# A change to a kernel

A Trainium2 kernel in raw Bass. Each change is traced through the code before it is run; then its result is given, and at the end why.

## The inputs

From the reference program:

~~~python
kernel_name = 'mk_adaln_ffn_d2_seqx_r8_590d56'
~~~

The reference program's inputs, by name, type and shape:

~~~text
x: float32 [16, 128, 256]
cond_2048: float32 [16, 256]
L0_cond_Wq: float32 [128, 128]
L0_cond_Wo: float32 [128, 128]
L0_ffn_lut: float32 [16]
L0_ffn_gate_idx: int32 [688, 256]
L0_ffn_up_idx: int32 [688, 256]
L0_ffn_down_idx: int32 [256, 688]
L1_cond_W_emb: float32 [256, 512]
L1_cond_b_emb: float32 [512]
L1_cond_g_norm: float32 [256]
L1_cond_W_qkv: float32 [256, 768]
L1_cond_g_q: float32 [16]
L1_cond_g_k: float32 [16]
L1_cond_W_out: float32 [256, 256]
L1_ffn_Wr: float32 [256, 4]
L1_ffn_br: float32 [4]
L1_ffn_Wg: float32 [4, 256, 1024]
L1_ffn_Wu: float32 [4, 256, 1024]
L1_ffn_Wd: float32 [4, 1024, 256]
~~~

## The kernel

This version passes the check below. Parts that the changes do not touch are left out, as marked.

~~~python
from contextlib import ExitStack
import numpy as np
import concourse.bass as bass
from concourse import mybir
F32 = mybir.dt.float32
BF16 = mybir.dt.bfloat16
I32 = mybir.dt.int32
ALU = mybir.AluOpType
ACT = mybir.ActivationFunctionType
AX = mybir.AxisListType
P = 128
B, D, T = 16, 128, 256
KT = T // P
H0, DK0 = 8, 16
PAIRS = H0 // 2
# ... lines 16 to 22 left out
E, FF = 4, 1024
# ... lines 24 to 29 left out
REST = ROW - T
# ... lines 31 to 33 left out
LG = 8
LPC = 512 // (2 * LG)
LCOLS = LPC * LG
LUSED = 2 * GCOLS + MT * T
# ... lines 38 to 45 stand in the diff
NEWTON = 3
C_V = C_ROWS + SLOTS
C_G = C_V + 1
C_R = C_G + LG
C_T = C_R + P
C_BV = C_T + 1
C_N = C_BV + B
def constants():
    c = np.zeros((P, C_N), np.float32)
    p = np.arange(P)
# ... lines 56 to 64 stand in the diff
    c[:, C_R:C_R + P] = np.arange(P)
    c[:, C_T] = p
    c[:, C_BV:C_BV + B] = P * (np.arange(B) - B)
    return c
def program(nc, x, cond, condT, consts, wqT, woT, lut, idx_all, w_emb, b_emb, g_norm, w_qkv, g_q, g_k,
            w_out, w_outT, w_r, b_r, w_all, out, tok_x, tok_r, idx_low):
    with ExitStack() as ctx:
        def sb(name, shape, dt=F32):
            return ctx.enter_context(nc.sbuf_tensor(name, shape, dt))
        def sem(name):
            return ctx.enter_context(nc.semaphore(name))
        PA, PB, PC, PD = (ctx.enter_context(nc.psum_tensor(n, [P, 1024], F32)) for n in ("PA", "PB", "PC", "PD"))
        cst = sb("cst", [P, C_N])
        ident = cst[:, C_ID:C_ID + P]
        identb = sb("identb", [P, P], BF16)
        ones = sb("ones", [P, P])
        ck = sb("ck", [P, KT, B])
        rows = sb("rows", [P, B, ROW])
        HALF = E * KT * FF
        arena = sb("arena", [P, 3 * HALF])
        at = [0]
        def f32(*shape):
            n = int(np.prod(shape))
            v = arena[:, at[0]:at[0] + n]
            at[0] += n
            return v
        def bf(*shape):
            n = int(np.prod(shape)) // 2
            v = arena[:, at[0]:at[0] + n].bitcast(BF16)
            at[0] += n
            return v
        w_parts = arena[:].bitcast(BF16)
        all_hi, all_lo = w_parts[:, 0:3 * HALF], w_parts[:, 3 * HALF:6 * HALF]
        (wg_hi, wu_hi, wd_hi), (wg_lo, wu_lo, wd_lo) = ([v[:, k * HALF:(k + 1) * HALF] for k in range(3)]
                                                        for v in (all_hi, all_lo))
        PIECE = 3 * HALF // B
# ... lines 101 to 107 stand in the diff
        at_w0 = at[0]
        w0t = bf(2, WCOLS).rearrange("p (h c) -> p h c", h=2)
        w0_hi, w0_lo = w0t[:, 0, :], w0t[:, 1, :]
        idx = arena[:, at_w0:at_w0 + WCOLS].bitcast(I32)
        idxb = arena[:, at_c:at_c + WCOLS // 2].bitcast(BF16)
        at_lookup = at[0]
# ... lines 114 to 120 stand in the diff
        assert max(at[0], at_hot) <= 3 * HALF
        def w0(w, which, kt, m):
            o = which * GCOLS + kt * INTER + m * P
            return w[:, o:o + P]
# ... lines 125 to 131 left out
        def part(shape, dt=F32):
            n = int(np.prod(shape[1:])) * (1 if dt == F32 else 2) // (1 if dt == F32 else 4)
            v = small[:, small_at[0]:small_at[0] + n]
            small_at[0] += n
            assert small_at[0] <= SMALL
            if dt != F32:
                v = v.bitcast(dt)
            names = "abcd"[:len(shape) - 1]
            if len(names) == 1:
# ... lines 141 to 154 stand in the diff
        mcol = part([P, KT, PAIRS, P], BF16)
        probs = sb("probs", [P, 4, 1024])
        vu = sb("vu", [P, 2, KT, H0, HS])
        cq = part([P, 2 * T])
        cn = part([P, T])
        wst = sb("wst", [P, 3, FF])
        rden = sb("rden", [P, 2 * T // HS])
# ... lines 162 to 171 left out
        wqkv = sb("wqkv", [P, KT, 3 * T])
# ... lines 173 to 204 left out
        ex = sb("ex", [P, B, E])
# ... lines 206 to 211 left out
        place = sb("place", [P, B, E])
# ... lines 213 to 216 left out
        pad = wst[0:1, 2, 0:REST]
# ... lines 218 to 222 left out
        xin = part([P, 2, T])
        xres = part([P, 2, REST])
        asel = part([P, B, P], BF16)
        eq = part([P, B, SLOTS])
        gs, hh = probs[:, 0, :], probs[:, 1, :]
        hT_hi, hT_lo = (probs[:, 2, n * 512:(n + 1) * 512].bitcast(BF16) for n in range(2))
        xT_hi, xT_lo = (probs[:, 3, n * T:(n + 1) * T].bitcast(BF16).rearrange("p (n t) -> p n t", n=2) for n in range(2))
        yo = probs[:, 3, 512:1024].rearrange("p (n t) -> p n t", n=2)
        S = {}
# ... lines 232 to 240 stand in the diff
            "ssq", "rstd", "nwx", "xr", "xt3", "xnT", "qkv", "sq", "raw", "mean", "ms", "nw", "qkn", "qg", "h4", "l4",
            "qT", "qTe", "kTe", "s3", "e3", "v1", "c3", "cq1", "rd3", "on", "oT", "t3", "te3", "lg",
            "wst00", "wst10", "wst20", "wst01", "wst11", "wst21", "wsh0", "wsh1", "wsl0", "wsl1", "wsl2",
            "rv", "r", "rx", "rp", "te", "slot", "rows", "asel", "bsel", "inv", "tokn",
            "xld0", "xld1", "res0", "res1", "tT", "th", "tl", "gu", "gs", "uu", "hm", "hT", "hTh", "hTl", "y", "yo", "so0", "so1")
        def unless_first(engine, semaphore, count):
            if not (isinstance(count, int) and count <= 0):
                engine.wait_ge(semaphore, count)
        def hot_rows(c):
            return idx_low[:, bass.ds(c * LHOT, LHOT)].unsqueeze(1).broadcast_to([LG, LUT, LHOT])
        block = ctx.enter_context(nc.Block())
        LAST = B - 1
        U = B // 2
        @block.sync
        def _(sp):
            def load_x(b, par):
# ... lines 257 to 267 stand in the diff
            sp.dma_start(idx, idx_all.rearrange("g (v c) -> (g v) c", v=LUT)).then_inc(S["idx"], 16)
            sp.dma_start(xall[:, 2:4], x[2:4].rearrange("b d t -> d b t")).then_inc(S["x_mid"], 16)
            load_mask(2, 0)
            load_mask(3, 1)
            sp.dma_start(wo1[:], woT).then_inc(S["wo1"], 16)
            sp.dma_start(xall[:, 4:B], x[4:B].rearrange("b d t -> d b t")).then_inc(S["x_rest"], 16)
            load_x(0, 0)
            load_x(1, 1)
            def load_next(i, par, mask=True):
                if mask:
                    load_mask(i + 3, 1 - par)
                sp.wait_ge(S["v"], i)
                load_x(i + 1, 1 - par)
            with sp.Fori(1, U - 1) as u:
# ... lines 282 to 285 left out
            sp.wait_ge(S["x1"], B)
            sp.wait_ge(S["pad"], 32)
            sp.dma_start(tok_r[0:TOK, 0:T].rearrange("(b p) t -> p b t", p=P), rows[:, :, T:2 * T]).then_inc(S["keep"], 16)
            def keep_tokens(b):
                sp.wait_ge(S["te3"], b + 1)
                sp.dma_start(tok_x[bass.ds(b * P, P), :], rows[:, bass.ds(b, 1), 0:T].rearrange("p b t -> p (b t)")
                             ).then_inc(S["kept"], 16)
            def weight_pieces(u, par):
                for n in range(3):
                    if not (isinstance(u, int) and u < 2):
                        sp.wait_ge(S[f"wsl{n}"], u - 1)
# ... lines 297 to 309 left out
            sp.wait_ge(S["rows"], 1)
            sp.dma_start(tok_r[0:TOK, T:REST].rearrange("(b p) t -> p b t", p=P), rows[:, :, 2 * T:ROW], allow_slow_non_contiguous=True).then_inc(S["wkept"], 16)
        @block.gpsimd
        def _(pool):
            nc.gpsimd.memset(ones[:], 1.0).then_inc(S["ones"], 1)
            nc.gpsimd.memset(wz[:], 0.0).then_inc(S["ones"], 1)
            nc.gpsimd.memset(pad, 0.0).then_inc(S["ones"], 1)
            def context_parts(b):
                pool.wait_ge(S["c"], b + 1)
                o = bass.ds(b * P, P)
                c32 = c_out.rearrange("p (k t) -> p k t", k=KT)
                nc.gpsimd.tensor_tensor(c_hi[:, :, o], c32, wz[:].unsqueeze(2).broadcast_to([P, KT, P]), ALU.add
                                        ).then_inc(S["ch"], 1)
                pool.wait_ge(S["ch"], b + 1)
                nc.gpsimd.tensor_tensor(c_lo[:, :, o], c32, c_hi[:, :, o], ALU.subtract).then_inc(S["cl"], 1)
            def projected(b, par, half):
# ... lines 326 to 331 stand in the diff
                    projected(i + 2, par, half)
                if before:
                    context_parts(i - 2)
            pool.wait_ge(S["x"], 16)
            projected(0, 0, 0)
            projected(1, 1, 0)
            nc.gpsimd.memset(vu[:], 1.0).then_inc(S["ones"], 1)
            pool.wait_ge(S["idx"], 16)
            nc.gpsimd.tensor_copy(idxb, idx).then_inc(S["idxc"], 1)
            pool.wait_ge(S["idxc"], 1)
            pool.dma_start(idx_low.rearrange("g (v c) -> (g v) c", v=LUT), idxb).then_inc(S["idxs"], 16)
            pool.wait_ge(S["x_mid"], 16)
# ... lines 344 to 350 stand in the diff
            pool.wait_ge(S["x_rest"], 16)
            body(2, 0, 2)
            with pool.Fori(1, U - 2) as u:
                body(2 * u + 1, 1, u + 1)
                body(2 * u + 2, 0, u + 2)
            body(LAST - 2, 1, U - 1)
            for dst, src in ((wemb[:], w_emb.rearrange("(k p) n -> p k n", p=P)), (bemb[:], b_emb), (gnorm[:], g_norm),
                             (gqk[:, 0, :], g_q.broadcast_to([P, DK1])), (gqk[:, 1, :], g_k.broadcast_to([P, DK1])),
                             (w2[:, :, 0:T], w_out.rearrange("(k p) n -> p k n", p=P)),
                             (w2T[:], w_outT.rearrange("(k p) n -> p k n", p=P)),
                             (wr[:], w_r.rearrange("(k p) n -> p k n", p=P)), (br[:], b_r.broadcast_to([P, E]))):
                pool.dma_start(dst, src).then_inc(S["small3"], 16)
            pool.dma_start(wqkv[:], w_qkv.rearrange("(k p) n -> p k n", p=P)).then_inc(S["wqkv"], 16)
            body(LAST - 1, 0, 0, after=False)
            body(LAST, 1, 0, after=False)
            context_parts(LAST - 1)
            context_parts(LAST)
            pool.wait_ge(S["ones"], 4)
            pool.dma_start(tok_x[TOK:TOK + 1, :], pad[:, 0:T]).then_inc(S["pad"], 16)
            pool.dma_start(tok_r[TOK:TOK + 1, :], pad).then_inc(S["pad"], 16)
# ... lines 371 to 381 left out
            def gather_in(j):
                if j >= 2:
                    pool.wait_ge(S["tT"], j - 1)
                pool.indirect_dma_start(xin[:, j % 2, :], None, tok_x,
                                        bass.IndirectOffsetOnAxis(ap=tokn[:, j:j + 1], axis=0)).then_inc(S[f"xld{j % 2}"], 16)
            def gather_rest(j):
                if j >= 2:
                    pool.wait_ge(S["yo"], j - 1)
                pool.indirect_dma_start(xres[:, j % 2, :], None, tok_r,
                                        bass.IndirectOffsetOnAxis(ap=tokn[:, j:j + 1], axis=0)).then_inc(S[f"res{j % 2}"], 16)
# ... lines 392 to 396 left out
            pool.wait_ge(S["pad"], 32)
            pool.wait_ge(S["kept"], 16 * B)
# ... lines 399 to 401 left out
            pool.wait_ge(S["keep"], 16)
            pool.wait_ge(S["wkept"], 16)
# ... lines 404 to 414 left out
        @block.scalar
        def _(act):
            act.dma_start(ck[:], condT).then_inc(S["ck"], 16)
# ... lines 418 to 435 stand in the diff
                    act.wait_ge(S["ctx"], b - 1)
                nc.scalar.copy(vu[:, par, :, :, 0:DK0], PD[:, 0:T].rearrange("p (k h d) -> p k h d", k=KT, h=H0)
                               ).then_inc(S["vu"], 1)
            def exps(b, c, s):
                unless_first(act, S["ctx"], b)
                act.wait_ge(S["st"], 8 * b + 2 * c + (1 - s) + 1)
                o = slice(s * 512, (s + 1) * 512)
                nc.scalar.activation(probs[:, c, o], PC[:, o], ACT.Exp, scale=SCALE0).then_inc(S["ex"], 1)
            def context_out(b):
                act.wait_ge(S["wo"], b + 1)
                unless_first(act, S["cl"], b)
                nc.scalar.copy(c_out, PD[:, T:2 * T]).then_inc(S["c"], 1)
            def looked_up(c):
                act.wait_ge(S["lmm"], c + 1)
                nc.scalar.copy(w0t[:, :, bass.ds(c * LCOLS, LCOLS)], PD[:, 512:1024].rearrange("p (h c) -> p h c", h=2)
                               ).then_inc(S["w0"], 1)
            def load_hot(c, par):
# ... lines 453 to 471 stand in the diff
                exps(i - 1, 2, 0)
                exps(i - 1, 3, 1)
                if before:
                    looked_up(i - 2)
                exps(i - 1, 3, 0)
                if after:
                    stacks(i + 1, 1 - par, 1)
            body(1, 1, before=False)
            body(2, 0)
            with act.Fori(1, U - 1) as u:
                body(2 * u + 1, 1)
                body(2 * u + 2, 0)
            body(LAST, 1, after=False)
# ... lines 485 to 498 left out
            def sum_squares(b):
# ... lines 500 to 502 left out
                nc.scalar.activation(sqx[:].unsqueeze(1), rows[:, bass.ds(b, 1), T:2 * T], ACT.Square,
                                     scale=T ** -0.5, accum_out=ssq[:, bass.ds(b, 1)]).then_inc(S["ssq"], 1)
            def gate_chunk(c, before=True):
                for m in range(MT):
# ... lines 507 to 519 left out
                    nc.scalar.copy(h_hi[0:n, m, :], hf[0:n, m % 2, :]).then_inc(S["hh"], 1)
# ... lines 521 to 530 left out
            def modulated(b):
# ... lines 532 to 534 left out
                for kt in range(KT):
                    nc.scalar.activation(xnT[:, kt, :], PB[:, 512 + kt * P:512 + (kt + 1) * P], ACT.Identity,
                                         scale=gcol[:, kt, bass.ds(b, 1)], bias=scol[:, kt, bass.ds(b, 1)]).then_inc(S["xnT"], 1)
            def squares(b):
                act.wait_ge(S["qkv"], 2 * b + 1)
                unless_first(act, S["mean"], b)
                nc.scalar.activation(sq, PB[:, 0:512], ACT.Square, scale=DK1 ** -0.5).then_inc(S["sq"], 1)
                unless_first(act, S["qkn"], 2 * b)
                nc.scalar.copy(qk_raw.rearrange("p a h d -> p (a h d)"), PB[:, 0:512]).then_inc(S["raw"], 1)
# ... lines 544 to 549 left out
            def high_parts(b):
# ... lines 551 to 553 left out
                nc.scalar.copy(q4[:, :, 0:2, :], qk[:, 0].unsqueeze(2).broadcast_to([P, H1, 2, DK1])).then_inc(S["h4"], 1)
                act.wait_ge(S["qkn"], 2 * b + 2)
                nc.scalar.copy(k4[:, :, 0::2, :], qk[:, 1].unsqueeze(2).broadcast_to([P, H1, 2, DK1])).then_inc(S["h4"], 1)
# ... lines 557 to 562 left out
            def qT_out(b):
                act.wait_ge(S["qT"], 2 * b + 1)
                unless_first(act, S["s3"], 2 * b)
                nc.scalar.copy(qT, PC[:, 0:512].bitcast(BF16)).then_inc(S["qTe"], 1)
            def result(b):
                act.wait_ge(S["t3"], b + 1)
                fixed()
                nc.scalar.copy(rows[:, bass.ds(b, 1), 0:T], PD[:, 512:512 + T].unsqueeze(1)).then_inc(S["te3"], 1)
# ... lines 571 to 606 left out
            nc.scalar.activation(ex[:], ex[:], ACT.Exp).then_inc(S["rx"], 1)
            def x_high(j, par):
                act.wait_ge(S["tT"], j + 1)
                nc.scalar.copy(xT_hi[:, par, :], PD[:, 0:T]).then_inc(S["th"], 1)
            def gate(j):
                act.wait_ge(S["gu"], j + 1)
                unless_first(act, S["hm"], j)
                nc.scalar.activation(gs, PA[:], ACT.Silu).then_inc(S["gs"], 1)
            def h_high(j):
                act.wait_ge(S["hT"], j + 1)
                unless_first(act, S["y"], j)
                nc.scalar.copy(hT_hi, PC[:]).then_inc(S["hTh"], 1)
# ... lines 619 to 630 left out
                tile(2 * u + 2, 0)
            for j in range(SLOTS - 2 + (SLOTS % 2 == 0), SLOTS):
                tile(j, j % 2, j + 1 < SLOTS)
            h_high(SLOTS - 1)
# ... lines 635 to 657 stand in the diff
                for kt in range(KT):
# ... lines 659 to 665 stand in the diff
                    ins = mm(PB[:, s * 512 + qt * T:s * 512 + (qt + 1) * T],
                             qs[r, par, c * T + qt * P:c * T + (qt + 1) * P], ks[r, par, c * T:(c + 1) * T],
                             start=True, stop=True)
                ins.then_inc(S["sa"], 1)
            def scores_T(b, par, c, s):
                pp, kt = c // KT, c % KT
                pe.wait_ge(S["q2"], b + 1)
                unless_first(pe, S["ex"], 8 * b + 2 * c + (1 - s) - 1)
                r = slice(64 * s, 64 * s + 64)
                for n in range(2):
                    pr = 2 * pp + n
                    ins = mm(PC[:, s * 512 + n * T:s * 512 + (n + 1) * T],
                             ks[r, par, pr * T + kt * P:pr * T + (kt + 1) * P], qs[r, par, pr * T:(pr + 1) * T],
                             start=True, stop=True)
                ins.then_inc(S["st"], 1)
            def contexts(b, par, pp):
                pe.wait_ge(S["vu"], b + 1)
                unless_first(pe, S["c"], b)
                pe.wait_ge(S["ex"], 8 * b + 4 * pp + 4)
# ... lines 685 to 690 left out
                if pp == 1:
                    ins.then_inc(S["ctx"], 1)
            def look_up(c, par, parts=range(4)):
                if 0 in parts:
                    pe.wait_ge(S["onehot"], c + 1)
                    pe.wait_ge(S["q2"], min(c + 2, B) if isinstance(c, int) else c + 2)
                    if isinstance(c, int) and c >= LAST:
                        pe.wait_ge(S["w0"], c)
                bank = PD[:, 512:1024].rearrange("p (h c) -> p h c", h=2)
                for j in range(parts[0] * LPC // 4, (parts[-1] + 1) * LPC // 4):
                    ins = mm(bank[:, :, j * LG:(j + 1) * LG], hot[:, par, j * P:(j + 1) * P],
                             lutw[:].rearrange("p h g -> p (h g)"), start=True, stop=True)
                if 3 in parts:
                    ins.then_inc(S["lmm"], 1)
            def max_rows(b):
                pe.wait_ge(S["mc"], 3 * b + 3)
                unless_first(pe, S["w0"], b - 1)
                M = PD[:, 512:1024].bitcast(BF16)
                for pr in range(PAIRS):
                    for qt in range(KT):
                        ins = pe.transpose(M[:, pr * T + qt * P:pr * T + (qt + 1) * P], mcol[:, qt, pr, :], identb[:])
                ins.then_inc(S["mt"], 1)
            def outputs0(b):
                pe.wait_ge(S["ct"], b + 1)
                pe.wait_ge(S["vu"], min(b + 2, B) if isinstance(b, int) else b + 2)
# ... lines 716 to 727 stand in the diff
            def body(i, par, half, before=True, after=True):
                other = 1 - par
                def pair(c, s):
                    scores(i, par, c, s)
# ... lines 732 to 764 stand in the diff
            pe.wait_ge(S["lutw"], 2)
            pe.wait_ge(S["wo1"], 16)
            body(2, 0, 0)
            with pe.Fori(1, U - 1) as u:
                body(2 * u + 1, 1, u)
                body(2 * u + 2, 0, u)
            body(LAST, 1, U - 1, after=False)
            for c in range(4):
                for s in range(2):
                    scores_T(LAST, 1, c, 1 - s)
                if c == 0:
                    project_v(LAST, 1, U - 1)
                    look_up(LAST - 1, 0)
# ... lines 778 to 784 left out
            def norm_and_router():
                pe.wait_ge(S["small3"], 16 * 9)
                pe.wait_ge(S["ck"], 16)
                pe.wait_ge(S["ex"], 8 * B)
# ... lines 789 to 841 left out
            pe.wait_ge(S["wqkv"], 16)
# ... lines 843 to 868 left out
            def scores1(b, c):
# ... lines 870 to 872 left out
                for s in range(2):
                    r = slice(64 * s, 64 * s + 64)
                    for n in range(4):
                        pr = 4 * c + n
# ... lines 877 to 927 left out
            mm(PB[:, 0:B * E], ones[:], flat, start=True, stop=True).then_inc(S["rp"], 1)
# ... lines 929 to 937 left out
            def tile_in(j, half, par):
                pe.wait_ge(S[f"xld{par}"], 16 * (half + 1))
# ... lines 940 to 974 left out
            def tile(j, half, par, more=True):
# ... lines 976 to 978 left out
                if more:
                    tile_in(j + 1, half + par, 1 - par)
                down(j - 1, expert_of(j - 1))
            tile_in(0, 0, 0)
            gate_up(0, 0, expert_of(0), PA, wg_hi, wg_lo, "gs", "gu")
# ... lines 984 to 991 left out
                tile(j, j // 2, j % 2, j + 1 < SLOTS)
            turn_h(SLOTS - 1)
            down(SLOTS - 1, expert_of(SLOTS - 1))
# ... lines 995 to 1010 stand in the diff
            def table():
                dve.wait_ge(S["lut"], 16)
                v.tensor_copy(lutw[:, 0, 0:1], lutc[:, 0:1]).then_inc(S["lutl"], 1)
                dve.wait_ge(S["lutl"], 1)
                v.tensor_tensor(lutc[:, 1:2], lutc[:, 0:1], lutw[:, 0, 0:1], ALU.subtract).then_inc(S["lutl"], 1)
                dve.wait_ge(S["lutl"], 2)
                for h in range(2):
                    v.tensor_scalar(lutw[:, h, :], cst[:, C_G:C_G + LG], lutc[:, h:h + 1], None, ALU.mult
                                    ).then_inc(S["lutw"], 1)
            def one_hot(c, par, half):
                if isinstance(c, int) and c < 2:
                    dve.wait_ge(S[f"hot_first{c}"], 16)
                else:
# ... lines 1024 to 1036 stand in the diff
                    unless_first(dve, S["mc"], 3 * b)
                v.tensor_reduce(nmax[:, c, s, :], PB[:, s * 512:(s + 1) * 512].rearrange("p (a k) -> p a k", k=T),
                                AX.X, ALU.max, negate=True).then_inc(S["max"], 1)
            def max_columns(b):
                dve.wait_ge(S["max"], 8 * b + 8)
                unless_first(dve, S["mt"], b)
                cols = mcol.rearrange("p q r (s m) -> p r s q m", s=2)
                v.tensor_copy(cols[:, :, :, :, ROW_MAX], nmax[:]).then_inc(S["mc"], 1)
                dve.wait_ge(S["mc"], 3 * b + 1)
                v.tensor_tensor(cols[:, :, :, :, ROW_MAX_LOW], nmax[:], cols[:, :, :, :, ROW_MAX], ALU.subtract).then_inc(S["mc"], 1)
                v.tensor_copy(mcol[:, :, :, ROW_ABSENT::64].rearrange("p q r s -> p q (r s)"),
                              nbig[:, :, bass.ds(b, 1)].broadcast_to([P, KT, 2 * PAIRS])).then_inc(S["mc"], 1)
            def add_max(b, par):
                dve.wait_ge(S["mt"], b + 1)
                v.tensor_tensor(qs[:, par, :], PD[:, 512:1024].bitcast(BF16), qs[:, par, :], ALU.add).then_inc(S["q2"], 1)
            def normalise(b, step):
                if step == 0:
                    dve.wait_ge(S["ctx"], b + 1)
                    v.transpose(cq, PD[:, 0:2 * T]).then_inc(S["cq"], 1)
                elif step == 1:
                    dve.wait_ge(S["cq"], b + 1)
                    v.reciprocal(rden[:], cq.rearrange("p (n d) -> p n d", d=HS)[:, :, DK0]).then_inc(S["rd"], 1)
                elif step == 2:
                    dve.wait_ge(S["rd"], b + 1)
                    v.tensor_tensor(cn.rearrange("p (n s d) -> p s n d", s=2, d=DK0),
                                    cq.rearrange("p (s n d) -> p s n d", s=2, d=HS)[:, :, :, 0:DK0],
                                    rden[:].rearrange("p (s n) -> p s n", s=2).unsqueeze(3).broadcast_to([P, 2, T // HS, DK0]),
                                    ALU.mult).then_inc(S["cn"], 1)
                else:
# ... lines 1066 to 1072 stand in the diff
                if before:
                    normalise(i - 2, 1)
                    normalise(i - 2, 2)
# ... lines 1076 to 1088 stand in the diff
                max_columns(i)
# ... lines 1090 to 1102 stand in the diff
            body(2, 0, 0)
            with dve.Fori(1, U - 1) as u:
                body(2 * u + 1, 1, u)
                body(2 * u + 2, 0, u)
            body(LAST, 1, U - 1, after=False)
# ... lines 1108 to 1113 left out
            dve.wait_ge(S["small3"], 16 * 9)
            for kt in range(KT):
                v.tensor_tensor(w2[:, kt, kt * P:(kt + 1) * P], w2[:, kt, kt * P:(kt + 1) * P], ident, ALU.add
                                ).then_inc(S["w2a"], 1)
                v.tensor_tensor(w2T[:, kt, kt * P:(kt + 1) * P], w2T[:, kt, kt * P:(kt + 1) * P], ident, ALU.add
                                ).then_inc(S["w2a"], 1)
            v.tensor_tensor(gg[:], gqk[:, 0], gqk[:, 1], ALU.mult).then_inc(S["gg"], 1)
# ... lines 1121 to 1123 left out
            v.tensor_scalar(gb[:], gb[:], -(DK1 ** 0.5), None, ALU.mult).then_inc(S["gb"], 1)
            dve.wait_ge(S["emb"], 1)
            for kt in range(KT):
                v.tensor_scalar(gcol[:, kt, :], PC[:, kt * B:(kt + 1) * B], bemb[:, kt:kt + 1], 1.0, ALU.add, ALU.add
                                ).then_inc(S["gcol"], 1)
                v.tensor_scalar(scol[:, kt, :], PC[:, (KT + kt) * B:(KT + kt + 1) * B], bemb[:, KT + kt:KT + kt + 1], None,
                                ALU.add).then_inc(S["gcol"], 1)
            dve.wait_ge(S["gcol"], 4)
            for kt in range(KT):
                v.tensor_scalar(gcol[:, kt, :], gcol[:, kt, :], gnorm[:, kt:kt + 1], None, ALU.mult).then_inc(S["gcol"], 1)
# ... lines 1134 to 1136 left out
            def hidden_chunk(c):
                for m in range(MT):
# ... lines 1139 to 1145 left out
                    v.tensor_tensor(hf[0:n, m % 2, :], PB[0:n, (m % 2) * 512:(m % 2 + 1) * 512], sil[0:n, m % 2, :],
                                    ALU.mult).then_inc(S["hf"], 1)
                    dve.wait_ge(S["hh"], k + 1)
                    v.tensor_tensor(h_lo[0:n, m, :], hf[0:n, m % 2, :], h_hi[0:n, m, :], ALU.subtract).then_inc(S["hl"], 1)
                dve.wait_ge(S["dn"], MT * c + MT)
                for t in range(TPC):
                    b = TPC * c + t
                    v.tensor_tensor(rows[:, bass.ds(b, 1), T:2 * T],
                                    (PC, PD)[t // 2][:, (t % 2) * 512:(t % 2) * 512 + T].unsqueeze(1),
                                    xall[:, bass.ds(b, 1), :], ALU.add).then_inc(S["x1"], 1)
# ... lines 1156 to 1169 left out
            v.tensor_scalar(ssq[:], ssq[:], EPS, None, ALU.add).then_inc(S["nwx"], 1)
# ... lines 1171 to 1187 left out
            def mean_squares(b):
                dve.wait_ge(S["sq"], b + 1)
                v.tensor_reduce(ms[:], sq.rearrange("p (h d) -> p h d", d=DK1), AX.X, ALU.add).then_inc(S["mean"], 1)
                dve.wait_ge(S["mean"], b + 1)
                v.tensor_scalar(ms[:], ms[:], EPS, None, ALU.add).then_inc(S["ms"], 1)
# ... lines 1193 to 1220 left out
            def low_parts(b):
                dve.wait_ge(S["h4"], 2 * b + 1)
                v.tensor_tensor(q4[:, :, 2:4, :], qk[:, 0].unsqueeze(2).broadcast_to([P, H1, 2, DK1]), q4[:, :, 0:2, :],
                                ALU.subtract).then_inc(S["l4"], 1)
                dve.wait_ge(S["h4"], 2 * b + 2)
                v.tensor_tensor(k4[:, :, 1::2, :], qk[:, 1].unsqueeze(2).broadcast_to([P, H1, 2, DK1]), k4[:, :, 0::2, :],
                                ALU.subtract).then_inc(S["l4"], 1)
            def contexts_by_token(b):
                dve.wait_ge(S["c3"], b + 1)
                v.transpose(cq1, PD[:, 0:H1 * HS]).then_inc(S["cq1"], 1)
            def denominators(b):
                dve.wait_ge(S["cq1"], b + 1)
                v.reciprocal(rden1[:], cq1.rearrange("p (n d) -> p n d", d=HS)[:, :, DK1]).then_inc(S["rd3"], 1)
            def quotients(b):
                dve.wait_ge(S["rd3"], b + 1)
                v.tensor_tensor(cn1.rearrange("p (n s d) -> p s n d", s=2, d=DK1),
                                cq1.rearrange("p (s n d) -> p s n d", s=2, d=HS)[:, :, :, 0:DK1],
                                rden1[:].rearrange("p (s n) -> p s n", s=2).unsqueeze(3).broadcast_to([P, 2, H1 // 2, DK1]),
                                ALU.mult).then_inc(S["on"], 1)
# ... lines 1240 to 1247 left out
            def weight_low(u, n, par, half):
                if n == 0:
                    dve.wait_ge(S[f"wsh{par}"], 16 * half + 16)
                dve.wait_ge(S[f"wst{n}{par}"], 16 * half + 16)
# ... lines 1252 to 1318 left out
            v.tensor_tensor(ex[:], lg[:], wide, ALU.subtract).then_inc(S["rx"], 1)
# ... lines 1320 to 1353 left out
            v.tensor_scalar(bsel[:, :, 1, :], eq, cst[:, C_T:C_T + 1], None, ALU.mult).then_inc(S["bsel"], 1)
            for h in range(2):
                o = slice(h * B // 2, (h + 1) * B // 2)
                v.tensor_tensor(asel[:, o], cst[:, C_R:C_R + P].unsqueeze(1).broadcast_to([P, B // 2, P]),
                                within[:, o].unsqueeze(2).broadcast_to([P, B // 2, P]), ALU.is_equal).then_inc(S["asel"], 1)
# ... lines 1359 to 1366 left out
            v.scalar_tensor_tensor(out=tokn[:], in0=PC[:, SLOTS:2 * SLOTS], scalar=float(TOK), in1=eq[:, 0, :], op0=ALU.add,
                                   op1=ALU.add).then_inc(S["tokn"], 1)
            def x_low(j, par):
                dve.wait_ge(S["th"], j + 1)
                v.tensor_tensor(xT_lo[:, par, :], PD[:, 0:T], xT_hi[:, par, :], ALU.subtract).then_inc(S["tl"], 1)
            def hidden(j):
# ... lines 1373 to 1375 left out
                v.tensor_tensor(hh, PB[:], gs, ALU.mult).then_inc(S["hm"], 1)
            def h_low(j):
                dve.wait_ge(S["hTh"], j + 1)
                unless_first(dve, S["y"], j)
                v.tensor_tensor(hT_lo, PC[:], hT_hi, ALU.subtract).then_inc(S["hTl"], 1)
            def result(j, par, half, back):
                dve.wait_ge(S["y"], j + 1)
                dve.wait_ge(S[f"res{par}"], 16 * half + 16)
                if back:
                    dve.wait_ge(S[f"so{par}"], 16 * half)
                v.scalar_tensor_tensor(out=yo[:, par, :], in0=PD[:, 512:512 + T], scalar=xres[:, par, T:T + 1],
                                       in1=xres[:, par, 0:T], op0=ALU.mult, op1=ALU.add).then_inc(S["yo"], 1)
# ... lines 1388 to 1405 left out
def kernel(x, cond_2048, L0_cond_Wq, L0_cond_Wo, L0_ffn_lut, L0_ffn_gate_idx, L0_ffn_up_idx, L0_ffn_down_idx,
# ... lines 1407 to 1417 left out
    arrays = {
        "x": x, "cond": cond_2048, "condT": np.asarray(cond_2048).T.reshape(KT, P, B).transpose(1, 0, 2),
        "consts": constants(), "wqT": np.asarray(L0_cond_Wq).T, "woT": np.asarray(L0_cond_Wo).T.reshape(2, GROUP, DK0, D).transpose(1, 0, 2, 3).reshape(D, D),
        "lut": np.tile(np.asarray(L0_ffn_lut), LG).reshape(P, 1),
# ... lines 1422 to 1441 left out
~~~

## The check

Each version is built for the chip and then run in the instruction-level simulator with its race detector on. The run must end, and the outputs must be finite and agree with the reference within bounds. A version can fail by a data race, a semaphore race, a deadlock, NaN or inf, wrong values, a read of memory that it has not written, or a refusal by the build. The simulator fills memory that was never written with NaN and refuses most reads of bytes that still belong to an earlier tile.

## Change 1, to the kernel above

~~~diff
--- before.py
+++ after.py
@@ -38,8 +38,9 @@
 LCH = -(-LUSED // LCOLS)
 WCOLS = LCH * LCOLS
 LHOT = LPC * P
-C_ID, C_TRI, C_EV, C_SQ, C_SK, C_ROWS = 0, P, 2 * P, 2 * P + 1, 2 * P + 2, 2 * P + 3
+C_ID, C_TRI, C_EV, C_SEL = 0, P, 2 * P, 2 * P + 1
 HS = 32
+C_ROWS = C_SEL + HS
 ROW_MAX, ROW_MAX_LOW, ROW_ABSENT = 3, 7, 11
 GROUP = P // HS
 RSQRT = 0x5f3759df
@@ -56,9 +57,8 @@
     c[:, C_ID:C_ID + P] = np.eye(P)
     c[:, C_TRI:C_TRI + P] = p[:, None] < p[None, :]
     r = p % 64
-    c[:, C_SQ] = np.where((p % 4 == 2) | (r == ROW_ABSENT), -1, 0)
-    c[:, C_SK] = np.where(p % 4 == 1, -1, np.where((r == ROW_MAX) | (r == ROW_MAX_LOW), 1, 0))
-    c[:, C_EV] = (r == ROW_MAX) | (r == ROW_MAX_LOW)
+    c[:, C_SEL:C_SEL + HS] = p[:, None] % HS == np.arange(HS)
+    c[:, C_EV] = (r == ROW_MAX) | (r == ROW_MAX_LOW) | (r == ROW_ABSENT)
     c[:, C_ROWS:C_ROWS + SLOTS] = np.arange(SLOTS)
     c[:, C_V] = p % LUT
     c[:, C_G:C_G + LG] = p[:, None] // LUT == np.arange(LG)
@@ -101,7 +101,7 @@
         SUB = PIECE // 3
         xall = f32(B, T).rearrange("p (b t) -> p b t", b=B)
         mk = f32(2, T).rearrange("p (b t) -> p b t", b=2)
-        absent = bf(B, T)[0:1].rearrange("p (b t) -> p b t", b=B)
+        present = bf(2, T).rearrange("p (b t) -> p b t", b=2)
         at_c = at[0]
         c_hi = bf(KT, TOK).rearrange("p (k t) -> p k t", k=KT)
         c_lo = bf(KT, TOK).rearrange("p (k t) -> p k t", k=KT)
@@ -114,7 +114,6 @@
         spread = bf(2, LHOT).rearrange("p (a c) -> p a c", a=2)
         hot = bf(2, LHOT).rearrange("p (a c) -> p a c", a=2)
         at_hot = at[0]
-        present = arena[0:1, at_lookup:at_lookup + B * T].rearrange("p (b t) -> p b t", b=B)
         at[0] = at_lookup
         h_hi = bf(MT, CH).rearrange("p (m t) -> p m t", m=MT)
         h_lo = bf(MT, CH).rearrange("p (m t) -> p m t", m=MT)
@@ -141,14 +140,16 @@
                 return v
             return v.rearrange(f"p ({' '.join(names)}) -> p {' '.join(names)}", **dict(zip(names, shape[1:])))
         wq1 = sb("wq1", [P, P])
-        wq3 = sb("wq3", [P, PAIRS, 2, 16, 4])
+        sel = sb("sel", [P, 2, 2, 2, 16, 4], BF16)
+        ph = sb("ph", [P, T], BF16)
+        pl = sb("pl", [P, T], BF16)
         wo1 = sb("wo1", [P, P])
         lutc = sb("lutc", [P, 2])
         lutw = sb("lutw", [P, 2, LG], BF16)
         nbig = sb("nbig", [P, KT, B])
         xs = part([P, 2, T])
         xm = part([P, 2, T])
-        absent_row = sb("absent_row", [1, P], BF16)
+        minus_row = sb("minus_row", [P, P], BF16)
         qs = part([P, 2, PAIRS * T], BF16)
         ks = part([P, 2, PAIRS * T], BF16)
         nmax = sb("nmax", [P, PAIRS, 2, KT])
@@ -232,9 +233,9 @@
         def new(*names):
             for n in names:
                 S[n] = sem("s_" + n)
-        new("warm", "x", "x_mid", "x_rest", "mk0", "mk1", "cond", "absent", "absent_row", "wo1", "cst", "ck", "wq", "lut", "small3", "wqkv", "idx", "idxc", "idxs", "hot0", "hot1", "hot_first0", "hot_first1", "pad", "keep", "kept", "wkept", "ones", "init", "wq3", "kprep",
+        new("warm", "x", "x_mid", "x_rest", "mk0", "mk1", "present", "minus_row", "wo1", "cst", "ck", "wq", "lut", "small3", "wqkv", "idx", "idxc", "idxs", "hot0", "hot1", "hot_first0", "hot_first1", "pad", "keep", "kept", "wkept", "ones", "init", "sel", "kprep",
             "lutl", "lutw", "onehot", "lmm", "w0",
-            "xm", "xs0", "xs1", "pq", "hi", "q3", "k3", "sa", "max", "mc", "mt", "q2", "st", "ex", "v", "vu", "ctx", "cq", "rd", "cn", "ct",
+            "xm", "xs0", "xs1", "pp", "ph", "pl", "pq", "k3", "sa", "max", "mc", "mt", "q2", "st", "ex", "v", "vu", "ctx", "cq", "rd", "cn", "ct",
             "wo", "c", "ch", "cl",
             "g", "sil", "u", "hf", "hh", "hl", "dn", "x1",
             "w2a", "w2r", "w2", "emb", "gcol", "gg", "gb", "gmx",
@@ -257,11 +258,10 @@
                 sp.dma_start(xs[:, par, :], x[bass.ds(b, 1)].rearrange("b d t -> d (b t)")).then_inc(S[f"xs{par}"], 16)
             def load_mask(b, par):
                 if not (isinstance(b, int) and b < 2):
-                    sp.wait_ge(S["xm"], b - 1)
+                    sp.wait_ge(S["present"], b - 1)
                 sp.dma_start(mk[:, par, :], cond[bass.ds(b, 1), :].broadcast_to([P, T])).then_inc(S[f"mk{par}"], 16)
             sp.dma_start(xall[:, 0:2], x[0:2].rearrange("b d t -> d b t")).then_inc(S["x"], 16)
             load_mask(0, 0)
-            sp.dma_start(present, cond.rearrange("(o b) t -> o b t", o=1)).then_inc(S["cond"], 16)
             sp.dma_start(wq1[:], wqT).then_inc(S["wq"], 16)
             sp.dma_start(cst[:], consts).then_inc(S["cst"], 16)
             load_mask(1, 1)
@@ -326,6 +326,7 @@
                 pool.wait_ge(S[f"mk{par}"], 16 * half + 16)
                 nc.gpsimd.tensor_tensor(xm[:, par, :].unsqueeze(1), xall[:, bass.ds(b, 1), :], mk[:, par, :].unsqueeze(1),
                                         ALU.mult).then_inc(S["xm"], 1)
+                nc.gpsimd.tensor_copy(present[:, par, :], mk[:, par, :]).then_inc(S["present"], 1)
             def body(i, par, half, before=True, after=True):
                 if after:
                     pool.wait_ge(S["pq"], 2 * i + 2)
@@ -344,7 +345,6 @@
             pool.wait_ge(S["pq"], 2)
             projected(2, 0, 1)
             pool.wait_ge(S["idxs"], 16)
-            pool.wait_ge(S["absent"], 2)
             for c in range(2):
                 pool.dma_start(spread[:, c, :], hot_rows(c)).then_inc(S[f"hot_first{c}"], 16)
             body(1, 1, 1, before=False)
@@ -418,18 +418,22 @@
             act.dma_start(lutc[:, 0:1], lut).then_inc(S["lut"], 16)
             act.wait_ge(S["ones"], 2)
             nc.scalar.activation(rden[:, 0:1], wz[:], ACT.Exp).then_inc(S["warm"], 1)
-            act.wait_ge(S["cond"], 16)
-            for o in (slice(0, 2), slice(2, B)):
-                nc.scalar.activation(absent[:, o], present[:, o], ACT.Identity, scale=-1.0, bias=1.0).then_inc(S["absent"], 1)
             def fixed():
                 act.wait_ge(S["cst"], 16)
             fixed()
+            def high(b):
+                act.wait_ge(S["pp"], b + 1)
+                unless_first(act, S["pq"], 2 * b)
+                nc.scalar.copy(ph[:], PA[:, 0:T]).then_inc(S["ph"], 1)
             def stacks(b, par, h):
                 o = slice(h * 512, (h + 1) * 512)
                 act.wait_ge(S["pq"], 2 * b + h + 1)
                 if not (isinstance(b, int) and b < 2):
                     act.wait_ge(S["st"], 8 * (b - 2) + 4 + 4 * h)
-                nc.scalar.activation(ks[:, par, o], PA[:, o], ACT.Identity, bias=cst[:, C_EV:C_EV + 1]).then_inc(S["hi"], 1)
+                both = PA[:].rearrange("p (n k t) -> p n k t", n=2, k=2)
+                nc.scalar.copy(qs[:, par, o].rearrange("p (n t) -> p n t", n=2), both[:, :, 0, :]).then_inc(S["k3"], 1)
+                nc.scalar.activation(ks[:, par, o].rearrange("p (n t) -> p n t", n=2), both[:, :, 1, :], ACT.Identity,
+                                     bias=cst[:, C_EV:C_EV + 1]).then_inc(S["k3"], 1)
             def values(b, par):
                 act.wait_ge(S["v"], b + 1)
                 if not (isinstance(b, int) and b < 2):
@@ -453,19 +457,22 @@
                 act.wait_ge(S["onehot"], c - 1)
                 act.dma_start(spread[:, par, :], hot_rows(c)).then_inc(S[f"hot{par}"], 16)
             for b in range(2):
+                high(b)
                 for h in range(2):
                     stacks(b, b, h)
             act.wait_ge(S["ones"], 4)
             def body(i, par, before=True, after=True):
                 if before:
                     load_hot(i, par)
+                if after:
+                    high(i + 1)
                 exps(i - 1, 0, 1)
                 exps(i - 1, 0, 0)
                 values(i - 1, 1 - par)
                 exps(i - 1, 1, 1)
+                exps(i - 1, 1, 0)
                 if after:
                     stacks(i + 1, 1 - par, 0)
-                exps(i - 1, 1, 0)
                 exps(i - 1, 2, 1)
                 if before:
                     context_out(i - 2)
@@ -635,23 +642,35 @@
         @block.tensor
         def _(pe):
             mm = nc.tensor.matmul
-            pe.wait_ge(S["wq3"], 4)
-            pe.wait_ge(S["absent_row"], 2)
+            pe.wait_ge(S["sel"], 5)
+            pe.wait_ge(S["minus_row"], 2)
             pe.wait_ge(S["cst"], 16)
             pe.wait_ge(S["init"], 2)
             pe.wait_ge(S["wq"], 16)
-            def project(b, par, pr):
-                if pr == 0:
-                    pe.wait_ge(S["xm"], b + 1)
-                if pr % 2 == 0:
-                    unless_first(pe, S["k3"], 2 * b + pr // 2 - 1)
-                if pr == 0 and isinstance(b, int):
-                    pe.wait_ge(S["absent"], 1 if b < 2 else 2)
-                o = slice(pr * T, (pr + 1) * T)
-                mm(PA[:, o], wq3[:, pr].rearrange("p a b c -> p (a b c)"), xm[:, par, :], start=True, stop=False)
-                ins = mm(PA[:, o], absent_row[:], absent[0:1, bass.ds(b, 1), :], start=False, stop=True)
-                if pr % 2:
-                    ins.then_inc(S["pq"], 1)
+            def project(b, par):
+                pe.wait_ge(S["xm"], b + 1)
+                unless_first(pe, S["k3"], 4 * b)
+                mm(PA[:, 0:T], wq1[:], xm[:, par, :], start=True, stop=True).then_inc(S["pp"], 1)
+            def place(b, par, h):
+                if h == 0:
+                    pe.wait_ge(S["ph"], b + 1)
+                    pe.wait_ge(S["pl"], b + 1)
+                    pe.wait_ge(S["present"], b + 1)
+                else:
+                    pe.wait_ge(S["k3"], 4 * b + 2)
+                def part(k, n, low):
+                    r = slice((2 * h + n) * HS, (2 * h + n + 1) * HS)
+                    return mm(PA[:, n * 512 + k * T:n * 512 + (k + 1) * T], sel[r, k, low].rearrange("p s d g -> p (s d g)"),
+                              (pl if low else ph)[r, :], start=not low, stop=bool(low and not k))
+                for k in range(2):
+                    for low in range(2):
+                        for n in range(2):
+                            part(k, n, low)
+                for n in range(2):
+                    r = slice((2 * h + n) * HS, (2 * h + n) * HS + 1)
+                    ins = mm(PA[:, n * 512 + T:n * 512 + 2 * T], minus_row[r, :], present[r, par, :],
+                             start=False, stop=True)
+                ins.then_inc(S["pq"], 1)
             def project_v(b, par, half):
                 pe.wait_ge(S[f"xs{par}"], 16 * (half + 1))
                 unless_first(pe, S["cq"], b)
@@ -659,7 +678,7 @@
                     ins = mm(PD[:, kt * P:(kt + 1) * P], xs[:, par, kt * P:(kt + 1) * P], wq1[:], start=True, stop=True)
                 ins.then_inc(S["v"], 1)
             def scores(b, par, c, s):
-                pe.wait_ge(S["k3"], 2 * b + c // 2 + 1)
+                pe.wait_ge(S["k3"], 4 * b + 2 * (c // 2) + 2)
                 unless_first(pe, S["max"], 8 * b + 2 * c + s - 1)
                 r = slice(64 * s, 64 * s + 64)
                 for qt in range(KT):
@@ -716,12 +735,15 @@
                 for qt in range(KT):
                     ins = mm(PD[:, T + qt * P:T + (qt + 1) * P], cT[:, qt * P:(qt + 1) * P], wo1[:], start=True, stop=True)
                 ins.then_inc(S["wo"], 1)
-            for pr in range(PAIRS):
-                project(0, 0, pr)
+            project(0, 0)
+            for h in range(2):
+                place(0, 0, h)
+            project(1, 1)
             for c in range(4):
                 for s in range(2):
                     scores(0, 0, c, s)
-                project(1, 1, c)
+                if c < 2:
+                    place(1, 1, c)
             pe.wait_ge(S["init"], 2)
             max_rows(0)
             pe.wait_ge(S["ones"], 4)
@@ -732,33 +754,29 @@
                     scores_T(i - 1, other, c, 1 - s)
                 scores(i, par, 0, 0)
                 if after:
-                    project(i + 1, other, 0)
+                    project(i + 1, other)
                 scores_T(i - 1, other, 0, 1)
                 pair(0, 1)
                 project_v(i - 1, other, half)
                 pair(1, 0)
                 if before:
                     look_up(i - 2, par, range(0, 1))
-                if after:
-                    project(i + 1, other, 1)
                 pair(1, 1)
                 if before:
                     look_up(i - 2, par, range(1, 2))
+                if after:
+                    place(i + 1, other, 0)
                 pair(2, 0)
                 if before:
                     outputs0(i - 2)
-                if after:
-                    project(i + 1, other, 2)
                 pair(2, 1)
                 if before:
-                    look_up(i - 2, par, range(2, 3))
+                    look_up(i - 2, par, range(2, 4))
                 pair(3, 0)
-                if before:
-                    look_up(i - 2, par, range(3, 4))
                 contexts(i - 1, other, 0)
                 pair(3, 1)
                 if after:
-                    project(i + 1, other, 3)
+                    place(i + 1, other, 1)
                 contexts(i - 1, other, 1)
                 max_rows(i)
             body(1, 1, 0, before=False)
@@ -995,16 +1013,19 @@
         @block.vector
         def _(dve):
             v = nc.vector
-            v.memset(wq3[:], 0.0).then_inc(S["wq3"], 1)
-            v.memset(absent_row[:], 0.0).then_inc(S["absent_row"], 1)
-            dve.wait_ge(S["absent_row"], 1)
-            v.memset(absent_row[:, ROW_ABSENT::64], 1.0).then_inc(S["absent_row"], 1)
+            v.memset(sel[:], 0.0).then_inc(S["sel"], 1)
+            v.memset(minus_row[:], 0.0).then_inc(S["minus_row"], 1)
+            dve.wait_ge(S["minus_row"], 1)
+            v.memset(minus_row[:, ROW_ABSENT::64], -1.0).then_inc(S["minus_row"], 1)
             v.memset(mcol, 0.0).then_inc(S["init"], 1)
-            dve.wait_ge(S["wq"], 16)
-            dve.wait_ge(S["wq3"], 1)
-            for s in range(3):
-                v.tensor_copy(wq3[:, :, :, :, s], wq1[:].rearrange("p (r a d) -> p r a d", r=PAIRS, a=2)).then_inc(S["wq3"], 1)
             dve.wait_ge(S["cst"], 16)
+            dve.wait_ge(S["sel"], 1)
+            one = cst[:, C_SEL:C_SEL + HS].rearrange("p (s d) -> p s d", s=2)
+            two = one.unsqueeze(3).broadcast_to([P, 2, 16, 2])
+            v.tensor_copy(sel[:, 0, 0, :, :, 0:2], two).then_inc(S["sel"], 1)
+            v.tensor_copy(sel[:, 0, 1, :, :, 2], one).then_inc(S["sel"], 1)
+            v.tensor_copy(sel[:, 1, 0, :, :, 0:3:2], two).then_inc(S["sel"], 1)
+            v.tensor_copy(sel[:, 1, 1, :, :, 1], one).then_inc(S["sel"], 1)
             v.tensor_copy(identb[:], ident).then_inc(S["init"], 1)
             dve.wait_ge(S["ck"], 16)
             v.tensor_scalar(nbig[:], ck[:], -NEG, None, ALU.mult).then_inc(S["kprep"], 1)
@@ -1024,13 +1045,10 @@
                     dve.wait_ge(S[f"hot{par}"], 16 * half)
                 unless_first(dve, S["lmm"], c - 1)
                 v.tensor_scalar(hot[:, par, :], spread[:, par, :], cst[:, C_V:C_V + 1], None, ALU.is_equal).then_inc(S["onehot"], 1)
-            def operands(b, par, h):
-                dve.wait_ge(S["hi"], 2 * b + h + 1)
-                o = slice(h * 512, (h + 1) * 512)
-                v.scalar_tensor_tensor(out=qs[:, par, o], in0=ks[:, par, o], scalar=cst[:, C_SQ:C_SQ + 1], in1=PA[:, o],
-                                       op0=ALU.mult, op1=ALU.add).then_inc(S["q3"], 1)
-                v.scalar_tensor_tensor(out=ks[:, par, o], in0=ks[:, par, o], scalar=cst[:, C_SK:C_SK + 1], in1=PA[:, o],
-                                       op0=ALU.mult, op1=ALU.add).then_inc(S["k3"], 1)
+            def low(b):
+                dve.wait_ge(S["ph"], b + 1)
+                unless_first(dve, S["pq"], 2 * b)
+                v.tensor_tensor(pl[:], PA[:, 0:T], ph[:], ALU.subtract).then_inc(S["pl"], 1)
             def maximum(b, c, s):
                 dve.wait_ge(S["sa"], 8 * b + 2 * c + s + 1)
                 if c == s == 0:
@@ -1066,7 +1084,7 @@
                     dve.wait_ge(S["cn"], b + 1)
                     unless_first(dve, S["wo"], b)
                     v.transpose(cT, cn).then_inc(S["ct"], 1)
-            def body(i, par, half, before=True, after=True, rest=True):
+            def body(i, par, half, before=True, after=True):
                 if before:
                     normalise(i - 2, 0)
                 maximum(i, 0, 0)
@@ -1076,13 +1094,11 @@
                 maximum(i, 0, 1)
                 if before:
                     normalise(i - 2, 3)
-                if rest:
-                    operands(i, par, 1)
+                if after:
+                    low(i + 1)
                 maximum(i, 1, 0)
                 maximum(i, 1, 1)
                 maximum(i, 2, 0)
-                if after:
-                    operands(i + 1, 1 - par, 0)
                 maximum(i, 2, 1)
                 maximum(i, 3, 0)
                 maximum(i, 3, 1)
@@ -1090,13 +1106,12 @@
                 one_hot(i - 1, 1 - par, half)
                 add_max(i, par)
             dve.wait_ge(S["kprep"], 1)
-            operands(0, 0, 0)
-            operands(0, 0, 1)
+            low(0)
+            low(1)
             for c in range(4):
                 for s in range(2):
                     maximum(0, c, s)
             max_columns(0)
-            operands(1, 1, 0)
             add_max(0, 0)
             table()
             body(1, 1, 0, before=False)
~~~

### Trace

Step 1. The diff, hunk by hunk.
- Constants: `C_SQ`, `C_SK` go; `C_SEL` has 32 columns; `C_EV` gains row 11; `C_ROWS` moves 259 to 289.
- Arena: `absent` (2048 words) becomes `present` bf16 `[P,2,T]` (256 words); the f32 `present` at `at_lookup` goes.
- SBUF: `wq3` becomes `sel`, `ph`, `pl`; `absent_row` becomes `minus_row` `[P,P]`.
- Semaphores: out `cond, absent, absent_row, wq3, hi, q3`; in `present, minus_row, sel, pp, ph, pl`.
- SP: mask loads wait `present`; the cond load goes.
- Pool: a copy `mk` to `present`; the `absent` wait goes.
- ACT: `high`; `stacks` writes `qs` and `ks` with two `k3` increments; `exps(i-1,1,0)` moves ahead of `stacks(i+1,..,0)`.
- PE: `project` (one fp32 matmul), `place` (selection matmuls), `scores` wait, new order.
- DVE: builds `sel` and `minus_row`; `operands` becomes `low`.

Step 2. Space. `wq3` took 4·2·16·4·4 = 2048 B. `sel` takes 1024 B, `ph` and `pl` 512 B each: 2048 B. `cst` grows 30 words, 120 B. The other rows keep their size. The total cannot be formed, and the growth is small. Semaphores stay at six for six.

Step 3. Do the selection matrices give the right stacks? `one[p,s,d]` is 1 where p%32 = 16s+d. `sel[...,k=0,low=0]` fills g = 0,1; `k=0,low=1` fills g = 2. So q carries hi, hi, lo, 0. For k=1, g = 0,2 get hi and g = 1 gets lo. The dot product is hi·hi + hi·lo + lo·hi, the same as the old `C_SQ`/`C_SK` arithmetic made. Row group (2h+n)·32 is pair 2h+n, matching `"p (r a d)"` in the old `wq3`. Column s·64+4d+g keeps the 64-row layout.

Step 4. Special rows. In k, rows 3 and 7 become 0+1. Row 11 is 1 from `C_EV` plus `minus_row` (-1 at columns 11 and 75) times present, so 1-present. In q rows 3, 7, 11 are 0 because g = 3 is never selected; `add_max` adds the maxima and `nbig` there. Before, q row 11 was absent-absent = 0. The values agree.

Step 5. has_written in a place. Bank 0 (n=0): `k=0 low=0` start, `k=0 low=1` adds and stops. Then `k=1 low=0` starts in the same bank and clears the bits of columns 0:256, whose group is already closed; the data stay. `k=1 low=1` and the `minus_row` matmul add onto columns 256:512, whose bits are set. No open group is cut. The PSUM page of the Trainium skill says only the bits are cleared, so q survives.

Step 6. Row tiles. n=0 uses rows 64h, n=1 rows 64h+32, each into its own bank. Could two row tiles meet in one bank? h=1 reuses bank 0 with other rows, but after `pe.wait_ge(S["k3"], 4 * b + 2)`, which needs `pq` 2b+1 on the last h=0 matmul. `project` with K=128 waits `k3` 4b, and `place(.,0)` waits `ph`, which follows `pp`. All ordered. Start partitions 0/32/64/96 are legal, both operands share them, and both are bf16.

Step 7. PA between ACT and DVE. `high(b)` reads bank 0 after `pp` b+1. `low(b)` reads it after `ph` b+1, so the two never share the bank at once. `place(b,.,0)` overwrites after `pl` b+1. `stacks` reads both banks after `pq` 2b+h+1, and the next writer waits for the second `k3`. For b=0: `k3` is 2 before `place(0,0,1)`, 4 before `project(1,1)`.

Step 8. Reuse of `ph` and `pl`. `high(b)` waits `pq` 2b, the end of `place(b-1,.,1)`; that place itself waited `pl` b, so `low(b-1)` has finished with `ph`. `low(b)` waits `pq` 2b as well.

Step 9. `xm`, `present`, `mk`. Pool writes slot i+2 after `pq` 2i+2, which follows the last readers of both `xm` and `present` for i. `load_mask(b)` waits `present` b-1, the copy for b-2. Does that cover the `xm` product, which also read `mk`? It precedes the copy in Pool's queue, and each Q7 core is FIFO over its own partitions; the copy's completion needs all cores. So the reader is done. PE waits `present` b+1 before reading it; K=1 rows at 0/32/64/96 are all written by the `[P,T]` copy.

Step 10. `qs` and `ks`. Both are written by ACT; `scores` wait 4b+2 for c<2 and 4b+4 otherwise, both halves covered. Overwrite waits `st` 8(b-2)+4+4h, the `scores_T` of pairs 2h, 2h+1. `add_max` reads `qs` after `mt`, behind `max`, `sa` and `k3`.

Step 11. Prologue for deadlock. PE: `project(0)`, ACT `high(0)`, DVE `low(0)`, `place(0,0)`, `stacks(0,0)` `k3`=2, `place(0,1)`, `stacks(0,1)` `k3`=4, `project(1)`, `high(1)`, `low(1)`, then scores. DVE sits in `low(1)` before its maxima, and PE issues `project(1)` before `scores(0..)`. `place(1,1,1)` needs `k3` 6, given by `stacks(1,0)` on `pq` 3. It runs on.

Step 12. Middle body, i=5. PE: `scores(5,0,0)`, `project(6)` needs `k3` 24, from `stacks(5,1)` at the end of ACT body 4, whose `pq` 12 and `st` 32 come from PE body 4. ACT: `high(6)` needs `pp` 7 and `pq` 12. DVE: `low(6)` after `maximum(5,0,1)`; PE issued `scores(5,0,1)` in `pair(0,1)` without needing it. `place(6,0)` follows `pair(1,1)` and needs `pl` 7. ACT reaches `stacks(6,0)` after `exps(4,1,0)`, whose `st` 36 is `pair(1,1)`. `pair(2,0)` needs `ex` 35, `pair(2,1)` `ex` 36: both issued before that stack. `place(6,1)` needs `k3` 26. `stacks(6,1)` needs `st` 40 (`pair(3,1)`) and `pq` 14, while `contexts(4,1)` needs `ex` 40, ahead of it in ACT. No cycle.

Step 13. Look-ups. `range(2, 4)` ends with part 3, so `lmm` still increments once, earlier than before; `looked_up` follows `exps(i-1,3,1)`, and `max_rows(i)` waits `w0` i-1. Nothing is inverted.

Step 14. Last body: `after=False` drops project, place, high and low together. `k3` ends at 64, `pq` at 32; Pool's last wait with `after` is i=13, `pq` 28.

Step 15. Removed waits. Pool's `absent` wait guarded f32 `present` under `spread`; that buffer no longer exists. DVE's `wq` wait served `wq3`; PE keeps its own. `sel` reaches 1+4 = 5, `minus_row` 2, as PE asks. `idxb` at the new `at_c` does not touch `present`.

Step 16. Names. `def place` in the tensor block hides the SBUF tensor `place` there. Printed PE lines do not use that tensor; left-out ones cannot be judged, nor can a leftover use of `hi` or `q3`.

Step 17. Weighing. No printed line yields a race, cycle or wrong value. The riskiest new access is `place` overwriting PA while ACT and DVE read it, closed by the waits on `ph`, `pl` and `k3` 4b+2. The forecast is a pass, with the rest of the risk in the hidden lines.

Verdict before the run: it passes the check (chance of passing: 86 in 100).

### Result

The version passed the check. It also gave the right result on a Trainium2 chip.

## Why change 1 passed

A near version failed with a data race:

~~~text
PsumBankConflict: PSUM bank conflict (core 0): PE WRITE(PA) and the earlier PE WRITE(PA) both use PSUM bank 1, partitions 0-31, and nothing orders them: the earlier instruction is PE instruction #5 and engine PE is only synchronized with PE instructions through #1. PSUM collision: two Tensor Engine matmuls from different row tiles (stationary operands at SBUF partitions 32 and 0, tiling mode 32x128) write the same PSUM bank quadrant (partitions 0-127 and 0-127) without ordering. The PE array runs different row tiles of one tiling mode concurrently; on trn2 this is NRT error 1004 (PSUM_COLLISION) at 4 or more fp32 columns per matmul and silently wrong sums at 1-2 columns.
[cut]
~~~

From that version to this one (the hunks that bear on the fault; 11 others are left out):

~~~diff
--- before.py
+++ after.py
@@ -102,5 +102,5 @@
         xall = f32(B, T).rearrange("p (b t) -> p b t", b=B)
         mk = f32(2, T).rearrange("p (b t) -> p b t", b=2)
-        absent = bf(B, T)[0:1].rearrange("p (b t) -> p b t", b=B)
+        present = bf(2, T).rearrange("p (b t) -> p b t", b=2)
         at_c = at[0]
         c_hi = bf(KT, TOK).rearrange("p (k t) -> p k t", k=KT)
@@ -151,5 +150,5 @@
         xs = part([P, 2, T])
         xm = part([P, 2, T])
-        absent_row = sb("absent_row", [1, P], BF16)
+        minus_row = sb("minus_row", [P, P], BF16)
         qs = part([P, 2, PAIRS * T], BF16)
         ks = part([P, 2, PAIRS * T], BF16)
@@ -329,7 +327,8 @@
                 nc.gpsimd.tensor_tensor(xm[:, par, :].unsqueeze(1), xall[:, bass.ds(b, 1), :], mk[:, par, :].unsqueeze(1),
                                         ALU.mult).then_inc(S["xm"], 1)
+                nc.gpsimd.tensor_copy(present[:, par, :], mk[:, par, :]).then_inc(S["present"], 1)
             def body(i, par, half, before=True, after=True):
                 if after:
-                    pool.wait_ge(S["pp"], i + 1)
+                    pool.wait_ge(S["pq"], 2 * i + 2)
                     projected(i + 2, par, half)
                 if before:
@@ -436,6 +431,8 @@
                 if not (isinstance(b, int) and b < 2):
                     act.wait_ge(S["st"], 8 * (b - 2) + 4 + 4 * h)
-                nc.scalar.copy(qs[:, par, o], PA[:, 0:512]).then_inc(S["k3"], 1)
-                nc.scalar.activation(ks[:, par, o], PA[:, 512:1024], ACT.Identity, bias=cst[:, C_EV:C_EV + 1]).then_inc(S["k3"], 1)
+                both = PA[:].rearrange("p (n k t) -> p n k t", n=2, k=2)
+                nc.scalar.copy(qs[:, par, o].rearrange("p (n t) -> p n t", n=2), both[:, :, 0, :]).then_inc(S["k3"], 1)
+                nc.scalar.activation(ks[:, par, o].rearrange("p (n t) -> p n t", n=2), both[:, :, 1, :], ACT.Identity,
+                                     bias=cst[:, C_EV:C_EV + 1]).then_inc(S["k3"], 1)
             def values(b, par):
                 act.wait_ge(S["v"], b + 1)
@@ -655,21 +652,22 @@
                 unless_first(pe, S["k3"], 4 * b)
                 mm(PA[:, 0:T], wq1[:], xm[:, par, :], start=True, stop=True).then_inc(S["pp"], 1)
-            def place(b, h):
+            def place(b, par, h):
                 if h == 0:
                     pe.wait_ge(S["ph"], b + 1)
                     pe.wait_ge(S["pl"], b + 1)
-                    if isinstance(b, int):
-                        pe.wait_ge(S["absent"], 1 if b < 2 else 2)
+                    pe.wait_ge(S["present"], b + 1)
                 else:
                     pe.wait_ge(S["k3"], 4 * b + 2)
                 def part(k, n, low):
                     r = slice((2 * h + n) * HS, (2 * h + n + 1) * HS)
-                    return mm(PA[:, k * 512 + n * T:k * 512 + (n + 1) * T], sel[r, k, low].rearrange("p s d g -> p (s d g)"),
+                    return mm(PA[:, n * 512 + k * T:n * 512 + (k + 1) * T], sel[r, k, low].rearrange("p s d g -> p (s d g)"),
                               (pl if low else ph)[r, :], start=not low, stop=bool(low and not k))
+                for k in range(2):
+                    for low in range(2):
+                        for n in range(2):
+                            part(k, n, low)
                 for n in range(2):
-                    for low in range(2):
-                        part(0, n, low)
-                        part(1, 1 - n, low)
-                    ins = mm(PA[:, 512 + (1 - n) * T:512 + (2 - n) * T], absent_row[:], absent[0:1, bass.ds(b, 1), :],
+                    r = slice((2 * h + n) * HS, (2 * h + n) * HS + 1)
+                    ins = mm(PA[:, n * 512 + T:n * 512 + 2 * T], minus_row[r, :], present[r, par, :],
                              start=False, stop=True)
                 ins.then_inc(S["pq"], 1)
@@ -1017,7 +1015,7 @@
             v = nc.vector
             v.memset(sel[:], 0.0).then_inc(S["sel"], 1)
-            v.memset(absent_row[:], 0.0).then_inc(S["absent_row"], 1)
-            dve.wait_ge(S["absent_row"], 1)
-            v.memset(absent_row[:, ROW_ABSENT::64], 1.0).then_inc(S["absent_row"], 1)
+            v.memset(minus_row[:], 0.0).then_inc(S["minus_row"], 1)
+            dve.wait_ge(S["minus_row"], 1)
+            v.memset(minus_row[:, ROW_ABSENT::64], -1.0).then_inc(S["minus_row"], 1)
             v.memset(mcol, 0.0).then_inc(S["init"], 1)
             dve.wait_ge(S["cst"], 16)
~~~

The easiest place to break was `place`, where matmuls from different row tiles share PA with nothing ordering them inside one call. The output `PA[:, n * 512 + k * T:n * 512 + (k + 1) * T]` ties the bank to n, and n also picks rows `(2 * h + n) * HS`. Bank 0 therefore sees only rows 64h and bank 1 only rows 64h+32. `minus_row[r, :]` and `present[r, par, :]` start at that same row. Between h=0 and h=1, `pe.wait_ge(S["k3"], 4 * b + 2)` orders the change of tile.

The near version wrote `PA[:, k * 512 + n * T:...]`, so both row tiles met in each bank, and its `absent_row[:]` matmul from partition 0 wrote bank 1. The message names bank 1 and stationary operands at partitions 32 and 0. The likely pair is that `absent_row` matmul and the earlier `part(1, 1 - n, low)`. With the layout changed, `stacks` reads through `both`.

The rule is in the message and the PSUM page: two different row tiles of one tiling mode may not write one bank × quadrant unordered.

The trace in hindsight. The forecast was right. Step 6 decided it: bank by n, row tile by n, and `k3` between the halves; steps 7 and 12 closed the readers of PA and the cycle.

Step 8 is false in one place: "that place itself waited `pl` b" is said of `place(b-1,.,1)`. Only the h == 0 branch waits on `pl`, so `place(b-1,.,0)` did; the h=1 call waits `k3` 4b-2. Its conclusion holds because PE keeps its order.

The pass settles the doubts of steps 2 and 16: the build accepts the space, and neither the hidden `place` name nor a leftover `hi` or `q3` breaks it. Both rested on left-out lines.

To carry over. When a change splits a matmul into K=32 pieces that share PSUM, list the start row and bank of every piece, K=1 correction matmuls included. Within a stretch with no wait or explicit drain each bank quadrant may see only one row tile of a tiling mode, and a change of tile there needs a wait or an explicit drain.
